# A change to a kernel

A Trainium2 kernel in Tile for eight cores. Each change is traced through the code before it is run; then its result is given, and at the end why.

## The inputs

From the reference program:

~~~python
kernel_name = 'mk_adaln_d1_jaxref_r8_43be52'
~~~

The reference program's inputs, by name, type and shape, before any split over the cores:

~~~text
L0_attn_x: bfloat16 [8, 512, 128]
L0_attn_Wq: bfloat16 [128, 1024]
L0_attn_Wk: bfloat16 [128, 1024]
L0_attn_Wv: bfloat16 [128, 1024]
L0_attn_Wo: bfloat16 [1024, 128]
L0_attn_bo: bfloat16 [128]
L0_ffn_Wqkv: bfloat16 [6, 128, 3072]
L0_ffn_q_scale: bfloat16 [6, 64]
L0_ffn_k_scale: bfloat16 [6, 64]
L0_ffn_Wo: bfloat16 [6, 1024, 128]
L0_ffn_ln_g: bfloat16 [6, 128]
L0_ffn_ln_b: bfloat16 [6, 128]
L0_ffn_W1: bfloat16 [6, 128, 682]
L0_ffn_b1: bfloat16 [6, 682]
L0_ffn_W2: bfloat16 [6, 341, 128]
L0_ffn_b2: bfloat16 [6, 128]
L0_c: bfloat16 [8, 128]
L0_wmod: bfloat16 [128, 768]
~~~

## The kernel

This version passes the check below.

~~~python
import math
import numpy as np
import ml_dtypes
import concourse.bass as bass
from concourse import mybir
BF = mybir.dt.bfloat16
F32 = mybir.dt.float32
I32 = mybir.dt.int32
ALU = mybir.AluOpType
AF = mybir.ActivationFunctionType
PSUM = bass.MemoryType.PSUM
T, C, H, D, W = 512, 128, 16, 64, 32
NB = T // 128
L = 6
HP = 300
HID = 341
CH = [(0, 128), (128, 128), (256, 85)]
EPS = 1e-5
def input_shard_spec():
    b = ("core_a", "core_b", "hbm")
    return {"L0_attn_x": (b, None, None), "L0_c": (b, None)}
def _rope_tables():
    half = np.arange(0, D, 2, dtype=np.float64)
    inv = 1.0 / 10000.0 ** (half / D)
    t = np.arange(T, dtype=np.float64)
    n = 256 if T == 256 else T
    fr = t[:, None] * inv[None, :]
    fr = np.concatenate([fr, fr], -1)
    base = (half + 0.4 * D) / (1.4 * D)
    power = (t - n // 2) / (W // 2)
    sc = base[None, :] ** power[:, None]
    sc = np.concatenate([sc, sc], -1)
    sgn = np.concatenate([-np.ones(D // 2), np.ones(D // 2)])[None, :]
    cos, sin = np.cos(fr), np.sin(fr) * sgn
    tab = np.stack([cos * sc, cos / sc, sin * sc, sin / sc], 1)
    tab = tab.reshape(NB, 128, 4, D).transpose(1, 0, 2, 3)
    return np.ascontiguousarray(tab.reshape(128, NB * 4 * D)).astype(np.float32)
def _const_bf():
    ident = np.eye(128)
    cen = np.eye(128) - 1.0 / 128
    avg = np.full((128, 128), 1.0 / 128)
    ones = np.ones((128, 128))
    sel = np.zeros((128, 2))
    sel[:64, 0] = 1
    sel[64:, 1] = 1
    p = np.arange(128)[:, None] % 64
    c = np.arange(96)[None, :]
    mask = np.tile(np.where((c >= p) & (c <= p + 32), 0.0, -1e30), (1, 4))
    dup = (np.arange(128)[None, :] % 64 == p).astype(float)
    cm = np.where(np.arange(128)[:, None] > np.arange(128)[None, :], -1e30, 0.0)
    m = np.concatenate([ident, cen, avg, ones, sel, dup, mask, cm], 1)
    return m.astype(np.float32).astype(ml_dtypes.bfloat16)
def kernel(tc, ins, outs):
    nc = tc.nc
    V, A, P, PE = nc.vector, nc.scalar, nc.gpsimd, nc.tensor
    cb_d = nc.inline_tensor(_const_bf(), name="cb_const")
    rope_d = nc.inline_tensor(_rope_tables(), name="rope_const")
    with tc.tile_pool(name="persist", bufs=1) as pp:
        cb = pp.tile([128, 128 * 6 + 2 + 384], BF, name="cb")
        ident, cen, avg, ones = (cb[:, 128 * i:128 * i + 128] for i in range(4))
        sel = cb[:, 512:514]
        dup = cb[:, 514:642]
        mask = cb[:, 642:1026]
        cmask = cb[:, 1026:1154]
        xin = pp.tile([128, NB, C], BF, name="xin")
        nc.scalar.dma_start(out=xin[:], in_=ins["L0_attn_x"][0].rearrange("(j p) d -> p j d", p=128))
        crow = pp.tile([1, 128], BF, name="crow")
        nc.sync.dma_start(out=crow[:], in_=ins["L0_c"][:, :])
        nc.sync.dma_start(out=cb[:], in_=cb_d[:, :])
        wmod = pp.tile([128, 768], BF, name="wmod")
        nc.scalar.dma_start(out=wmod[:], in_=ins["L0_wmod"][:, :])
        vec = pp.tile([32, 128], BF, name="vec")
        b1r = pp.tile([6, 2 * HID], BF, name="b1r")
        qsr = pp.tile([1, 2, L * D], BF, name="qsr")
        wo0 = pp.tile([128, 8, 128], BF, name="wo0")
        rope = pp.tile([128, NB, 4, D], F32, name="rope")
        V.memset(vec[:], 0.0)
        nc.gpsimd.dma_start(out=vec[0:6, :], in_=ins["L0_ffn_ln_g"][:, :])
        nc.gpsimd.dma_start(out=vec[6:12, :], in_=ins["L0_ffn_ln_b"][:, :])
        nc.gpsimd.dma_start(out=vec[12:18, :], in_=ins["L0_ffn_b2"][:, :])
        nc.gpsimd.dma_start(out=vec[18:19, :], in_=ins["L0_attn_bo"][:].unsqueeze(0))
        nc.gpsimd.dma_start(out=b1r[:], in_=ins["L0_ffn_b1"][:, :])
        nc.gpsimd.dma_start(out=qsr[:, 0], in_=ins["L0_ffn_q_scale"][:, :].rearrange("l d -> (l d)").unsqueeze(0))
        nc.gpsimd.dma_start(out=qsr[:, 1], in_=ins["L0_ffn_k_scale"][:, :].rearrange("l d -> (l d)").unsqueeze(0))
        wo, w1, w2 = [], [], []
        for l in range(L):
            wo.append(pp.tile([128, 8, 128], BF, name=f"wo{l}"))
            w1.append(pp.tile([128, 2 * HID], BF, name=f"w1{l}"))
            w2.append(pp.tile([128, 3, 128], BF, name=f"w2{l}"))
        def load_layer(l):
            nc.sync.dma_start(out=wo[l][:], in_=ins["L0_ffn_Wo"][l].rearrange("(k p) d -> p k d", p=128))
            nc.sync.dma_start(out=w1[l][:], in_=ins["L0_ffn_W1"][l])
            nc.sync.dma_start(out=w2[l][:, 0:2], in_=ins["L0_ffn_W2"][l][0:256, :].rearrange("(k p) d -> p k d", p=128))
            nc.sync.dma_start(out=w2[l][0:85, 2], in_=ins["L0_ffn_W2"][l][256:341, :])
        y = pp.tile([128, NB, C], BF, name="y")
        epst = pp.tile([128, 2], F32, name="epst")
        V.memset(epst[:, 0:1], EPS)
        V.memset(epst[:, 1:2], 10.0 * math.log(2.0))
        A.preload_act_table_set("natural_log_exp_and_others")
        vcol = pp.tile([128, 32], F32, name="vcol")
        vbf = pp.tile([128, 32], BF, name="vbf")
        b1c = pp.tile([128, L, 6], F32, name="b1c")
        b1p = pp.tile([128, L, 6], F32, name="b1p")
        mod = pp.tile([128, 8], F32, name="mod")
        scb = pp.tile([128, 2, 2, L, D], BF, name="scb")
        sg = pp.tile([128, 8], F32, name="sg")
        sgb = pp.tile([128, 2], BF, name="sgb")
        sgn = pp.tile([128, 2], F32, name="sgn")
        gab = pp.tile([128, 2], F32, name="gab")
        rec_all = pp.tile([128, L + 1, NB, 16], F32, name="rec_all")
        def body(safe, tag):
            with tc.tile_pool(name="ps" + tag, bufs=1, space=PSUM) as ps, \
                 tc.tile_pool(name="res" + tag, bufs=2) as res, \
                 tc.tile_pool(name="wk" + tag, bufs=2) as wk, \
                 tc.tile_pool(name="lay" + tag, bufs=2) as lay, \
                 tc.tile_pool(name="one" + tag, bufs=1) as one:
                def pj():
                    return ps.tile([128, 512], F32, name="pj", tag="pj", bufs=3)
                def tp():
                    return ps.tile([128, 1024], BF, name="tp", tag="ms", bufs=2)
                def sp():
                    return ps.tile([128, 2, 512], F32, name="sp", tag="sp", bufs=1)
                def op():
                    return ps.tile([128, 512], F32, name="op", tag="op", bufs=1)
                def ms():
                    return ps.tile([128, 512], F32, name="ms", tag="ms", bufs=2)
                vbuf, pbuf = [], []
                for i in range(6):
                    t = one.tile([128, 16, 65], BF, name=f"v{i}")
                    P.memset(t[:, :, 64:65], 1.0)
                    vbuf.append(t)
                for i in range(2):
                    pbuf.append(one.tile([128, 16, 256], BF, name=f"pb{i}"))
                def load_nle():
                    return A.preload_act_table_set("natural_log_exp_and_others")
                def layernorm(src_bf):
                    xc = ms()
                    PE.matmul(xc[:, 0:256], lhsT=cen, rhs=src_bf, start=True, stop=True)
                    sq = wk.tile([128, 256], BF, name="lnsq", tag="lnsq")
                    A.activation(sq[:], xc[:, 0:256], AF.Square)
                    PE.matmul(xc[:, 256:512], lhsT=avg, rhs=sq[:], start=True, stop=True)
                    ln = wk.tile([128, 256], F32, name="lnln", tag="lnln")
                    A.activation(ln[:], xc[:, 256:512], AF.Ln, bias=epst[:, 0:1])
                    A.activation(ln[:], ln[:], AF.Exp, scale=-0.5)
                    return xc, ln
                def make_xs(xf, xs, h):
                    a, b = 256 * h, 256 * h + 256
                    V.tensor_copy(xs[0:64, a:b], xf[0:64, a:b])
                    e = min(b, T - 1)
                    V.tensor_copy(xs[64:128, a + 1:e + 1], xf[64:128, a:e])
                def out_T(on, ot, jj):
                    pt = tp()
                    for p in range(8):
                        PE.transpose(pt[:, 128 * p:128 * p + 128], on[:, 128 * p:128 * p + 128], ident)
                    A.copy(ot[:, :, 128 * jj:128 * jj + 128], pt[:].rearrange("p (k t) -> p k t", k=8))
                def normalise(o, rec, on_ap):
                    o4 = o[:, 0:260].rearrange("p (i x) -> p i x", i=4)
                    V.reciprocal(rec, o4[:, :, 64])
                    V.tensor_tensor(on_ap, o4[:, :, 0:64], rec.unsqueeze(2).to_broadcast([128, 4, 64]), ALU.mult)
                S = {}
                wq0 = lay.tile([128, 3, 1024], BF, name="wq0", tag="wqkv")
                for i, nm in ((2, "Wv"), (0, "Wq"), (1, "Wk")):
                    nc.sync.dma_start(out=wq0[:, i], in_=ins["L0_attn_" + nm][:, :])
                if not safe:
                    nc.scalar.dma_start(out=wo0[:], in_=ins["L0_attn_Wo"][:, :].rearrange("(k p) d -> p k d", p=128))
                    nc.sync.dma_start(out=rope[:], in_=rope_d[:, :].rearrange("p (j k d) -> p j k d", j=NB, k=4))
                    for l in range(L):
                        load_layer(l)
                    pc = tp()
                    PE.transpose(pc[:, 0:1], crow[:], ident[0:1, 0:1])
                    V.tensor_scalar(sg[:, 0:1], pc[:, 0:1], -1.0, 87.0, ALU.mult, ALU.min)
                    V.tensor_copy(sg[:, 4:5], pc[:, 0:1])
                    A.activation(sg[:, 1:2], sg[:, 0:1], AF.Exp)
                    V.tensor_scalar(sg[:, 1:2], sg[:, 1:2], 1.0, None, ALU.add)
                    V.reciprocal(sg[:, 2:3], sg[:, 1:2])
                    V.tensor_tensor(sg[:, 3:4], sg[:, 2:3], sg[:, 4:5], ALU.mult)
                    V.tensor_copy(sgb[:, 0:1], sg[:, 3:4])
                    V.tensor_tensor(sgb[:, 1:2], sg[:, 3:4], sgb[:, 0:1], ALU.subtract)
                    pm = ms()
                    for k in range(6):
                        for i in range(2):
                            PE.matmul(pm[:, k:k + 1], lhsT=wmod[:, 128 * k:128 * k + 128], rhs=sgb[:, i:i + 1], start=(i == 0), stop=(i == 1))
                    m3 = mod[:, 0:6].rearrange("p (g k) -> p g k", k=3)
                    pm3 = pm[:, 0:6].rearrange("p (g k) -> p g k", k=3)
                    V.tensor_copy(m3[:, :, 0], pm3[:, :, 0])
                    V.tensor_scalar(m3[:, :, 1], pm3[:, :, 1], 1.0, None, ALU.add)
                    V.tensor_scalar(sgn[:], pm3[:, :, 2], 0.0, 2.0, ALU.is_ge, ALU.mult)
                    V.tensor_scalar(sgn[:], sgn[:], -1.0, None, ALU.add)
                    V.tensor_scalar(gab[:], pm3[:, :, 2], -1.0, 0.25, ALU.mult, ALU.max)
                    V.tensor_tensor(gab[:], pm3[:, :, 2], gab[:], ALU.max)
                    V.tensor_tensor(m3[:, :, 2], sgn[:], gab[:], ALU.mult)
                st = wk.tile([128, NB, 6], F32, name="st", bufs=1)
                mv = wk.tile([128, NB, 2], F32, name="mv", bufs=1)
                for j in range(NB):
                    V.bn_stats(st[:, j], xin[:, j])
                    V.bn_aggr(mv[:, j], st[:, j])
                r0 = wk.tile([128, NB], F32, name="r0", bufs=1)
                A.activation(r0[:], mv[:, :, 1], AF.Ln, bias=epst[:, 0:1])
                A.activation(r0[:], r0[:], AF.Exp, scale=-0.5)
                xn0 = wk.tile([128, NB, C], BF, name="xn0", tag="m1")
                ph = tp()
                for j in range(NB):
                    V.tensor_scalar(xn0[:, j], xin[:, j], mv[:, j, 0:1], r0[:, j:j + 1], ALU.subtract, ALU.mult)
                    PE.transpose(ph[:, 128 * j:128 * j + 128], xn0[:, j], ident)
                hT = wk.tile([128, T], BF, name="hT", tag="m1")
                V.tensor_scalar(hT[:], ph[:, 0:512], mod[:, 1:2], mod[:, 0:1], ALU.mult, ALU.add)
                xT = one.tile([128, T], BF, name="xT")
                qk0 = lay.tile([128, 2, 8, T], BF, name="qk0", tag="qkT")
                x1 = one.tile([128, T], F32, name="x1")
                x1b = one.tile([128, T], BF, name="x1b")
                def proj0(p):
                    for i in range(2):
                        b = pj()
                        PE.matmul(b[:], lhsT=wq0[:, i, 128 * p:128 * p + 128], rhs=hT[:], start=True, stop=True)
                        (A.copy if i else V.tensor_copy)(qk0[:, i, p], b[:])
                def v0(j):
                    for i in range(2):
                        b = pj()
                        PE.matmul(b[:], lhsT=hT[:, 128 * j:128 * j + 128], rhs=wq0[:, 2, 512 * i:512 * i + 512], start=True, stop=True)
                        (A.copy if i else V.tensor_copy)(vbuf[j][:, 8 * i:8 * i + 8, 0:64], b[:].rearrange("p (h d) -> p h d", d=64))
                def pair0(h, p):
                    if p == 0:
                        S["on", h] = wk.tile([128, 2, 1024], BF, name="on0", tag="t1")
                    e = wk.tile([128, 2, 896], BF, name="e0", tag=("t2", "qn")[p % 2])
                    q0 = 256 * h
                    ko = 512 * h
                    groups = [[(0, 0, 256), (1, 256, 256)]] * h + [[(2 * h, 0, 256), (2 * h + 1, 256, 128)]]
                    for gi_, grp in enumerate(groups):
                        diag = gi_ == h
                        if p % 2 == 0:
                            st_ = sp()
                            sb = [st_[:, 0], st_[:, 1]]
                        else:
                            sb = [pj()[:], pj()[:]]
                        n = grp[-1][1] + grp[-1][2]
                        for par in range(2):
                            if diag:
                                for (i, o, w_) in grp:
                                    PE.matmul(sb[par][:, o:o + 128], lhsT=ident, rhs=cmask, start=(o == 0), stop=False, skip_group_check=True)
                        for (i, o, w_) in grp:
                            for par in range(2):
                                r = 64 * par
                                qq = q0 + 256 - w_
                                PE.matmul(sb[par][:, o:o + w_], lhsT=qk0[r:r + 64, 1, p, 128 * i:128 * i + 128],
                                          rhs=qk0[r:r + 64, 0, p, qq:qq + w_], start=not diag, stop=True, skip_group_check=True)
                        eo = 512 * gi_
                        if p % 2 == 0:
                            A.activation(e[:, :, eo:eo + n], st_[:, :, 0:n], AF.Exp, scale=0.125)
                        else:
                            for par in range(2):
                                A.activation(e[:, par, eo:eo + n], sb[par][:, 0:n], AF.Exp, scale=0.125)
                    o = op()
                    for jj in range(2):
                        j = 2 * h + jj
                        for par in range(2):
                            for i in range(j + 1):
                                c = 256 * i + (128 * jj if i <= 2 * h else 0)
                                k = 65 * (2 * jj + par)
                                PE.matmul(o[:, k:k + 65], lhsT=e[:, par, c:c + 128], rhs=vbuf[i][:, 2 * p + par], start=(i == 0), stop=(i == j))
                    o4 = o[:, 0:260].rearrange("p (j a x) -> p j a x", j=2, a=2)
                    rec = rec_all[:, L, 2 * h:2 * h + 2, 2 * p:2 * p + 2]
                    V.reciprocal(rec, o4[:, :, :, 64])
                    V.tensor_tensor(S["on", h][:, :, 128 * p:128 * p + 128].rearrange("p j (a d) -> p j a d", a=2), o4[:, :, :, 0:64],
                                    rec.unsqueeze(3).to_broadcast([128, 2, 2, 64]), ALU.mult)
                    if p == 7:
                        S["ot0"] = wk.tile([128, 8, 256], BF, name="ot0", tag="ot")
                        for jj in range(2):
                            out_T(S["on", h][:, jj], S["ot0"], jj)
                def prep2():
                    pt = tp()
                    PE.transpose(pt[:, 0:32], vec[:], ident[0:32, 0:32])
                    V.tensor_copy(vcol[:], pt[:, 0:32])
                    V.tensor_copy(vbf[:], pt[:, 0:32])
                    pb = tp()
                    for k in range(6):
                        off, n = CH[k % 3]
                        off += HID * (k // 3)
                        PE.transpose(pb[0:n, 8 * k:8 * k + 6], b1r[:, off:off + n], ident[0:6, 0:6])
                    for k in range(6):
                        n = CH[k % 3][1]
                        V.tensor_copy(b1p[0:n, :, k], pb[0:n, 8 * k:8 * k + 6])
                    for i in range(2):
                        pq = pj()
                        PE.matmul(pq[:, 0:L * D], lhsT=ones[0:1, :], rhs=qsr[:, i], start=True, stop=True)
                        A.copy(scb[:, 0, i].rearrange("p l d -> p (l d)"), pq[:, 0:L * D])
                    for s_ in range(2):
                        P.tensor_copy(scb[:, 1, :, :, 32 * s_:32 * s_ + 32], scb[:, 0, :, :, 32 - 32 * s_:64 - 32 * s_])
                def tail0(h):
                    c0 = slice(256 * h, 256 * h + 256)
                    po = ms()
                    for k in range(8):
                        PE.matmul(po[:, 0:256], lhsT=wo0[:, k], rhs=S["ot0"][:, k], start=(k == 0), stop=(k == 7))
                    tmp = wk.tile([128, 256], F32, name="tmp0", tag="f1")
                    V.tensor_scalar(tmp[:], po[:, 0:256], vcol[:, 18:19], mod[:, 2:3], ALU.add, ALU.mult)
                    V.tensor_tensor(x1[:, c0], tmp[:], xT[:, c0], ALU.add)
                    V.tensor_copy(x1b[:, c0], x1[:, c0])
                    if h == 0:
                        S["xf", 0] = res.tile([128, T], F32, name="xf", tag="xf")
                        S["xs", 0] = res.tile([128, T], BF, name="xs", tag="xs")
                        V.memset(S["xs", 0][64:128, 0:1], 0.0)
                    xc, rs = layernorm(x1b[:, c0])
                    t = wk.tile([128, 256], F32, name="lnt", tag="f1")
                    V.tensor_tensor(t[:], xc[:, 0:256], rs[:], ALU.mult)
                    V.tensor_scalar(S["xf", 0][:, c0], t[:], mod[:, 4:5], mod[:, 3:4], ALU.mult, ALU.add)
                    make_xs(S["xf", 0], S["xs", 0], h)
                def setup(l):
                    tab = lay.tile([128, NB, 4, D], BF, name="tab")
                    for k in range(4):
                        P.tensor_tensor(tab[:, :, k], rope[:, :, k],
                                        scb[:, k // 2, k % 2, l].unsqueeze(1).to_broadcast([128, NB, D]), ALU.mult)
                    w = lay.tile([128, 3072], BF, name="wqkv", tag="wqkv")
                    nc.sync.dma_start(out=w[:], in_=ins["L0_ffn_Wqkv"][l])
                    S["tab", l], S["w", l] = tab, w
                    if safe:
                        return
                    pw = pj()
                    for k in range(6):
                        off, n = CH[k % 3]
                        off += HID * (k // 3)
                        PE.matmul(pw[0:n, k:k + 1], lhsT=w1[l][:, off:off + n], rhs=vbf[:, 6 + l:7 + l], start=True, stop=True)
                    for n, ks in ((128, (0, 1)), (128, (3, 4)), (85, (2,)), (85, (5,))):
                        sl = slice(ks[0], ks[-1] + 1)
                        V.tensor_tensor(b1c[0:n, l, sl], pw[0:n, sl], b1p[0:n, l, sl], ALU.add)
                    P.tensor_scalar(w1[l][:], w1[l][:], vcol[:, l:l + 1], 1.0, ALU.mult, ALU.mult)
                def norms(l, j):
                    tk = slice(128 * j, 128 * j + 128)
                    xs, w = S["xs", l], S["w", l]
                    rn = wk.tile([128, 32], F32, name="rn", bufs=3)
                    sqs = []
                    for g in range(4):
                        b = pj()
                        for k in range(4):
                            p = 4 * g + k
                            PE.matmul(b[:, 128 * k:128 * k + 128], lhsT=w[:, 128 * p:128 * p + 128], rhs=xs[:, tk], start=True, stop=True)
                        sq = wk.tile([128, 512], BF, name="sq", bufs=5)
                        A.activation(sq[:], b[:], AF.Square)
                        sqs.append(sq)
                    ss = pj()
                    for p in range(16):
                        PE.matmul(ss[:, 2 * p:2 * p + 2], lhsT=sqs[p // 4][:, 128 * (p % 4):128 * (p % 4) + 128], rhs=sel, start=True, stop=True)
                    lns = wk.tile([128, 32], F32, name="lns")
                    V.tensor_scalar(lns[:], ss[:, 0:32], 1e-24, None, ALU.max)
                    A.activation(lns[:], lns[:], AF.Ln, scale=float(2.0 ** 20))
                    A.activation(rn[:], lns[:], AF.Exp, scale=-0.5, bias=epst[:, 1:2])
                    S["rn", l, j] = rn
                def prep(l, j):
                    xs, w, tab = S["xs", l], S["w", l], S["tab", l]
                    tk = slice(128 * j, 128 * j + 128)
                    if j == 0:
                        S["qkT", l] = lay.tile([128, 16, T], BF, name="qkT", tag="qkT")
                    qkT = S["qkT", l]
                    rn = S["rn", l, j]
                    qn = wk.tile([128, 2048], BF, name="qn")
                    for i in range(4):
                        b = pj()
                        PE.matmul(b[:], lhsT=xs[:, tk], rhs=w[:, 512 * i:512 * i + 512], start=True, stop=True)
                        V.tensor_tensor(qn[:, 512 * i:512 * i + 512].rearrange("p (h d) -> p h d", d=64),
                                        b[:].rearrange("p (h d) -> p h d", d=64),
                                        rn[:, 8 * i:8 * i + 8].unsqueeze(2).to_broadcast([128, 8, 64]), ALU.mult)
                    vt = vbuf[((l + 1) * NB + j) % 6]
                    for i in range(2):
                        b = pj()
                        PE.matmul(b[:], lhsT=xs[:, tk], rhs=w[:, 2048 + 512 * i:2560 + 512 * i], start=True, stop=True)
                        A.copy(vt[:, 8 * i:8 * i + 8, 0:64], b[:].rearrange("p (h d) -> p h d", d=64))
                    t1 = wk.tile([128, 2048], BF, name="t1")
                    t2 = wk.tile([128, 2048], BF, name="t2", tag="t2")
                    for q in range(2):
                        cs = slice(1024 * q, 1024 * q + 1024)
                        qv = qn[:, cs].rearrange("p (h d) -> p h d", h=16)
                        V.tensor_tensor(t1[:, cs].rearrange("p (h d) -> p h d", h=16), qv,
                                        tab[:, j, q].unsqueeze(1).to_broadcast([128, 16, 64]), ALU.mult)
                        t2v = t2[:, cs].rearrange("p (h d) -> p h d", h=16)
                        for s in range(2):
                            V.tensor_tensor(t2v[:, :, 32 * s:32 * s + 32], qv[:, :, 32 - 32 * s:64 - 32 * s],
                                            tab[:, j, 2 + q, 32 * s:32 * s + 32].unsqueeze(1).to_broadcast([128, 16, 32]), ALU.mult)
                        for g in range(2):
                            b = pj()
                            for p in range(4):
                                c = 1024 * q + 512 * g + 128 * p
                                PE.matmul(b[:, 128 * p:128 * p + 128], lhsT=t1[:, c:c + 128], rhs=ident, start=True, stop=False)
                                PE.matmul(b[:, 128 * p:128 * p + 128], lhsT=t2[:, c:c + 128], rhs=ident, start=False, stop=True)
                            A.copy(qkT[:, 8 * q + 4 * g:8 * q + 4 * g + 4, tk], b[:].rearrange("p (k t) -> p k t", k=4))
                def attn(l, j):
                    qkT = S["qkT", l]
                    vt = vbuf[((l + 1) * NB + j) % 6]
                    vp = vbuf[((l + 1) * NB + j - 1) % 6]
                    pb = pbuf[j % 2]
                    on = wk.tile([128, 1024], BF, name="on", tag="on")
                    t0 = 128 * j
                    for g in range(2):
                        s = sp()
                        for par in range(2):
                            r = 64 * par
                            PE.matmul(s[:, par, 0:384], lhsT=dup[r:r + 64], rhs=mask[r:r + 64], start=True, stop=True)
                        for i in range(4):
                            for par in range(2):
                                r = 64 * par
                                p = 4 * g + i
                                o0 = 96 * i
                                qT, kT = qkT[r:r + 64, p], qkT[r:r + 64, 8 + p]
                                kw = dict(start=False, stop=True, skip_group_check=True)
                                PE.matmul(s[0:64, par, o0:o0 + 96], lhsT=kT[:, t0:t0 + 64], rhs=qT[:, t0:t0 + 96], **kw)
                                PE.matmul(s[64:128, par, o0:o0 + 64], lhsT=kT[:, t0 + 64:t0 + 128], rhs=qT[:, t0 + 64:t0 + 128], **kw)
                                if j:
                                    PE.matmul(s[64:128, par, o0 + 64:o0 + 96], lhsT=kT[:, t0 - 64:t0], rhs=qT[:, t0:t0 + 32], **kw)
                        e = wk.tile([128, 8, 96], BF, name="e", bufs=3)
                        A.activation(e[:].rearrange("p (a i) c -> p a (i c)", a=2), s[:, :, 0:384], AF.Exp, scale=8.0)
                        for q in range(2):
                            r = 64 * q
                            (V if q else P).tensor_copy(pb[r:r + 64, 8 * g:8 * g + 8, r:r + 96], e[r:r + 64])
                        for par in range(2):
                            o = op()
                            for i in range(4):
                                PE.matmul(o[:, 65 * i:65 * i + 65], lhsT=pb[:, 8 * g + 4 * par + i, 0:128], rhs=vt[:, 8 * g + 2 * i + par],
                                          start=(i == 0), stop=True, skip_group_check=True)
                            if j:
                                for i in range(4):
                                    PE.matmul(o[:, 65 * i:65 * i + 65], lhsT=pb[:, 8 * g + 4 * par + i, 128:256], rhs=vp[:, 8 * g + 2 * i + par],
                                              start=False, stop=True, skip_group_check=True)
                            normalise(o, rec_all[:, l, j, 8 * g + 4 * par:8 * g + 4 * par + 4],
                                      on[:, 512 * g:512 * g + 512].rearrange("p (i a d) -> p a i d", i=4, a=2)[:, par])
                    if j % 2 == 0:
                        S["ot", l, j // 2] = wk.tile([128, 8, 256], BF, name="ot", tag="ot")
                    out_T(on, S["ot", l, j // 2], j % 2)
                def tail(l, h):
                    with tc.high_priority(offset=HP):
                        tail_(l, h)
                def tail_(l, h):
                    c0 = slice(256 * h, 256 * h + 256)
                    if h == 0:
                        S["xa", l] = res.tile([128, T], F32, name="xa", tag="xa")
                        S["xas", l] = res.tile([128, T], BF, name="xas", tag="xas")
                        V.memset(S["xas", l][64:128, 0:1], 0.0)
                        S["xf", l + 1] = res.tile([128, T], F32, name="xf", tag="xf")
                        if l < L - 1:
                            S["xs", l + 1] = res.tile([128, T], BF, name="xs", tag="xs")
                            V.memset(S["xs", l + 1][64:128, 0:1], 0.0)
                    xa, xas, xf, xn_ = S["xa", l], S["xas", l], S["xf", l], S["xf", l + 1]
                    po = ms()
                    ot = S["ot", l, h]
                    for k in range(8):
                        PE.matmul(po[:, 0:256], lhsT=wo[l][:, k], rhs=ot[:, k], start=(k == 0), stop=(k == 7))
                    V.tensor_tensor(xa[:, c0], po[:, 0:256], xf[:, c0], ALU.add)
                    make_xs(xa, xas, h)
                    xc, rs = layernorm(xas[:, c0])
                    xn = wk.tile([128, 256], BF, name="xn")
                    V.tensor_tensor(xn[:], xc[:, 0:256], rs[:], ALU.mult)
                    gl = wk.tile([128, 3, 256], BF, name="gl")
                    hh = wk.tile([128, 3, 256], BF, name="hh")
                    ga, gb, va = ms(), ms(), pj()
                    gd = [ga[:, 0:256], ga[:, 256:512], gb[:, 0:256]]
                    vd = [va[:, 0:256], va[:, 256:512], gb[:, 256:512]]
                    for k in range(3):
                        off, n = CH[k]
                        gm = PE.matmul(gd[k][0:n], lhsT=w1[l][:, HID + off:HID + off + n], rhs=xn[:], start=True, stop=True)
                    for k in range(3):
                        off, n = CH[k]
                        PE.matmul(vd[k][0:n], lhsT=w1[l][:, off:off + n], rhs=xn[:], start=True, stop=True)
                    for k in range(3):
                        n = CH[k][1]
                        gi = A.activation(gl[0:n, k], gd[k][0:n], AF.Gelu, bias=b1c[0:n, l, 3 + k:4 + k])
                        if k == 0:
                            tc.add_manual_dep(gi.ins, gm.ins.name, mybir.DependencyInfo(mybir.DependencyClass.Sync, mybir.DependencyReason.DATA), reason="gelus together")
                        V.scalar_tensor_tensor(hh[0:n, k], vd[k][0:n], b1c[0:n, l, k:k + 1], gl[0:n, k], ALU.add, ALU.mult)
                    ld = load_nle()
                    tc.add_manual_dep(ld.ins, gi.ins.name, mybir.DependencyInfo(mybir.DependencyClass.NoSync, mybir.DependencyReason.DATA), reason="table")
                    po = ms()
                    for k in range(3):
                        n = CH[k][1]
                        PE.matmul(po[:, 0:256], lhsT=w2[l][0:n, k], rhs=hh[0:n, k], start=(k == 0), stop=(k == 2))
                    V.scalar_tensor_tensor(xn_[:, c0], po[:, 0:256], vcol[:, 12 + l:13 + l], xa[:, c0], ALU.add, ALU.add)
                    if l < L - 1:
                        make_xs(xn_, S["xs", l + 1], h)
                v0(0)
                v0(1)
                for p in range(8):
                    proj0(p)
                    pair0(0, p)
                if not safe:
                    prep2()
                setup(0)
                for t in pbuf:
                    P.memset(t[:], 0.0)
                px = tp()
                for j in range(NB):
                    PE.transpose(px[:, 128 * j:128 * j + 128], xin[:, j], ident)
                A.copy(xT[:], px[:, 0:512])
                tail0(0)
                v0(2)
                v0(3)
                pair0(1, 0)
                norms(0, 0)
                for p in range(1, 4):
                    pair0(1, p)
                prep(0, 0)
                for p in range(4, 8):
                    pair0(1, p)
                norms(0, 1)
                for l in range(L):
                    prep(l, 1)
                    if l == 0:
                        tail0(1)
                    else:
                        tail(l - 1, 1)
                    attn(l, 0)
                    norms(l, 2)
                    attn(l, 1)
                    prep(l, 2)
                    norms(l, 3)
                    tail(l, 0)
                    if l < L - 1:
                        setup(l + 1)
                    prep(l, 3)
                    if l < L - 1:
                        norms(l + 1, 0)
                    attn(l, 2)
                    if l < L - 1:
                        prep(l + 1, 0)
                        norms(l + 1, 1)
                    attn(l, 3)
                tail(L - 1, 1)
                yT = wk.tile([128, T], BF, name="yT", tag="m1")
                V.scalar_tensor_tensor(yT[:], S["xf", L][:], mod[:, 5:6], x1[:], ALU.mult, ALU.add)
                pt = tp()
                yv = yT[:].rearrange("c (p j) -> c j p", j=NB)
                for j in range(NB):
                    PE.transpose(pt[:, 128 * j:128 * j + 128], yv[:, j], ident)
                V.tensor_copy(y[:].rearrange("p j d -> p (j d)"), pt[:, 0:512])
        body(False, "a")
        every = pp.tile([128, 8, NB * C], BF, name="every")
        with tc.collective(replica_groups=[list(range(8))], shared_outs=[every[:]], sems=1) as cc:
            (recv,) = cc.sems
            cc.remote_dma_broadcast_einops(every[:], y[:].rearrange("p j d -> p (j d)"), remote_sem=recv, repeat="R p f -> S p R f")
            cc.wait_inc(recv, 16, acquire=[every[:]])
        nc.sync.dma_start(out=outs[0][:, :, :].rearrange("r (p j) d -> p r (j d)", j=NB), in_=every[:])
~~~

## The check

Each version is built for the chip and then run in the instruction-level simulator with its race detector on. The run must end, and the outputs must be finite and agree with the reference within bounds. A version can fail by a data race, a semaphore race, a deadlock, NaN or inf, wrong values, a read of memory that it has not written, or a refusal by the build. The simulator fills memory that was never written with NaN and refuses most reads of bytes that still belong to an earlier tile. Tile gives a tile its slot at its first write; tiles of one tag take their slots in the order in which the code first writes them, while other ready work may be reordered; a deadlock over slots is found when the kernel is built.

## Change 1, to the kernel above

~~~diff
--- before.py
+++ after.py
@@ -13,6 +13,7 @@
 NB = T // 128
 L = 6
 HP = 300
+LO = 1e-30
 HID = 341
 CH = [(0, 128), (128, 128), (256, 85)]
 EPS = 1e-5
@@ -48,7 +49,9 @@
     mask = np.tile(np.where((c >= p) & (c <= p + 32), 0.0, -1e30), (1, 4))
     dup = (np.arange(128)[None, :] % 64 == p).astype(float)
     cm = np.where(np.arange(128)[:, None] > np.arange(128)[None, :], -1e30, 0.0)
-    m = np.concatenate([ident, cen, avg, ones, sel, dup, mask, cm], 1)
+    qi, ci = np.arange(128)[:, None], np.arange(256)[None, :]
+    nm = np.where((ci >= qi + 96) & (ci <= qi + 128), 0.0, -1e30)
+    m = np.concatenate([ident, cen, avg, ones, sel, dup, mask, cm, cm.T, nm], 1)
     return m.astype(np.float32).astype(ml_dtypes.bfloat16)
 def kernel(tc, ins, outs):
     nc = tc.nc
@@ -56,32 +59,27 @@
     cb_d = nc.inline_tensor(_const_bf(), name="cb_const")
     rope_d = nc.inline_tensor(_rope_tables(), name="rope_const")
     with tc.tile_pool(name="persist", bufs=1) as pp:
-        cb = pp.tile([128, 128 * 6 + 2 + 384], BF, name="cb")
+        cb = pp.tile([128, 128 * 9 + 2 + 384], BF, name="cb")
         ident, cen, avg, ones = (cb[:, 128 * i:128 * i + 128] for i in range(4))
         sel = cb[:, 512:514]
         dup = cb[:, 514:642]
         mask = cb[:, 642:1026]
         cmask = cb[:, 1026:1154]
+        cmask_n = cb[:, 1154:1282]
+        nmask = cb[:, 1282:1538]
         xin = pp.tile([128, NB, C], BF, name="xin")
         nc.scalar.dma_start(out=xin[:], in_=ins["L0_attn_x"][0].rearrange("(j p) d -> p j d", p=128))
         crow = pp.tile([1, 128], BF, name="crow")
         nc.sync.dma_start(out=crow[:], in_=ins["L0_c"][:, :])
         nc.sync.dma_start(out=cb[:], in_=cb_d[:, :])
-        wmod = pp.tile([128, 768], BF, name="wmod")
-        nc.scalar.dma_start(out=wmod[:], in_=ins["L0_wmod"][:, :])
         vec = pp.tile([32, 128], BF, name="vec")
-        b1r = pp.tile([6, 2 * HID], BF, name="b1r")
-        qsr = pp.tile([1, 2, L * D], BF, name="qsr")
-        wo0 = pp.tile([128, 8, 128], BF, name="wo0")
+        wo0 = pp.tile([128, 8, 128], BF, name="wo_attn")
         rope = pp.tile([128, NB, 4, D], F32, name="rope")
         V.memset(vec[:], 0.0)
         nc.gpsimd.dma_start(out=vec[0:6, :], in_=ins["L0_ffn_ln_g"][:, :])
         nc.gpsimd.dma_start(out=vec[6:12, :], in_=ins["L0_ffn_ln_b"][:, :])
         nc.gpsimd.dma_start(out=vec[12:18, :], in_=ins["L0_ffn_b2"][:, :])
         nc.gpsimd.dma_start(out=vec[18:19, :], in_=ins["L0_attn_bo"][:].unsqueeze(0))
-        nc.gpsimd.dma_start(out=b1r[:], in_=ins["L0_ffn_b1"][:, :])
-        nc.gpsimd.dma_start(out=qsr[:, 0], in_=ins["L0_ffn_q_scale"][:, :].rearrange("l d -> (l d)").unsqueeze(0))
-        nc.gpsimd.dma_start(out=qsr[:, 1], in_=ins["L0_ffn_k_scale"][:, :].rearrange("l d -> (l d)").unsqueeze(0))
         wo, w1, w2 = [], [], []
         for l in range(L):
             wo.append(pp.tile([128, 8, 128], BF, name=f"wo{l}"))
@@ -157,11 +155,32 @@
                     o4 = o[:, 0:260].rearrange("p (i x) -> p i x", i=4)
                     V.reciprocal(rec, o4[:, :, 64])
                     V.tensor_tensor(on_ap, o4[:, :, 0:64], rec.unsqueeze(2).to_broadcast([128, 4, 64]), ALU.mult)
+                def safe_softmax(q_ap, k_ap, n, mask_ap, scale, dsts):
+                    s = ms()
+                    mw = mask_ap.shape[1]
+                    PE.matmul(s[:, 0:n], lhsT=q_ap, rhs=k_ap, start=True, stop=False, skip_group_check=True)
+                    PE.matmul(s[:, n - mw:n], lhsT=ident, rhs=mask_ap, start=False, stop=True, skip_group_check=True)
+                    m = wk.tile([128, 2], F32, name="smax")
+                    V.tensor_reduce(m[:, 0:1], s[:, 0:n], mybir.AxisListType.X, ALU.max)
+                    V.tensor_scalar(m[:, 1:2], m[:, 0:1], -scale, None, ALU.mult)
+                    pn = wk.tile([128, 512], BF, name="pn", tag="sq", bufs=5)
+                    A.activation(pn[:, 0:n], s[:, 0:n], AF.Exp, bias=m[:, 1:2], scale=scale)
+                    pt = tp()
+                    for i, d in enumerate(dsts):
+                        PE.transpose(pt[:, 128 * i:128 * i + 128], pn[:, 128 * i:128 * i + 128], ident)
+                        V.tensor_copy(d, pt[:, 128 * i:128 * i + 128])
                 S = {}
                 wq0 = lay.tile([128, 3, 1024], BF, name="wq0", tag="wqkv")
                 for i, nm in ((2, "Wv"), (0, "Wq"), (1, "Wk")):
                     nc.sync.dma_start(out=wq0[:, i], in_=ins["L0_attn_" + nm][:, :])
                 if not safe:
+                    wmod = wk.tile([128, 768], BF, name="wmod", tag="gl")
+                    nc.scalar.dma_start(out=wmod[:], in_=ins["L0_wmod"][:, :])
+                    b1r = wk.tile([6, 2 * HID], BF, name="b1r", tag="hh")
+                    qsr = wk.tile([1, 2, L * D], BF, name="qsr", tag="hh")
+                    nc.gpsimd.dma_start(out=b1r[:], in_=ins["L0_ffn_b1"][:, :])
+                    nc.gpsimd.dma_start(out=qsr[:, 0], in_=ins["L0_ffn_q_scale"][:, :].rearrange("l d -> (l d)").unsqueeze(0))
+                    nc.gpsimd.dma_start(out=qsr[:, 1], in_=ins["L0_ffn_k_scale"][:, :].rearrange("l d -> (l d)").unsqueeze(0))
                     nc.scalar.dma_start(out=wo0[:], in_=ins["L0_attn_Wo"][:, :].rearrange("(k p) d -> p k d", p=128))
                     nc.sync.dma_start(out=rope[:], in_=rope_d[:, :].rearrange("p (j k d) -> p j k d", j=NB, k=4))
                     for l in range(L):
@@ -224,31 +243,39 @@
                     e = wk.tile([128, 2, 896], BF, name="e0", tag=("t2", "qn")[p % 2])
                     q0 = 256 * h
                     ko = 512 * h
-                    groups = [[(0, 0, 256), (1, 256, 256)]] * h + [[(2 * h, 0, 256), (2 * h + 1, 256, 128)]]
-                    for gi_, grp in enumerate(groups):
-                        diag = gi_ == h
-                        if p % 2 == 0:
-                            st_ = sp()
-                            sb = [st_[:, 0], st_[:, 1]]
-                        else:
-                            sb = [pj()[:], pj()[:]]
-                        n = grp[-1][1] + grp[-1][2]
+                    if safe:
                         for par in range(2):
-                            if diag:
-                                for (i, o, w_) in grp:
-                                    PE.matmul(sb[par][:, o:o + 128], lhsT=ident, rhs=cmask, start=(o == 0), stop=False, skip_group_check=True)
-                        for (i, o, w_) in grp:
+                            r = 64 * par
+                            for jj in range(2):
+                                j = 2 * h + jj
+                                safe_softmax(qk0[r:r + 64, 0, p, 128 * j:128 * j + 128], qk0[r:r + 64, 1, p, 0:128 * j + 128], 128 * j + 128, cmask_n, 0.125,
+                                             [e[:, par, 256 * i + (128 * jj if i <= 2 * h else 0):][:, 0:128] for i in range(j + 1)])
+                    else:
+                        groups = [[(0, 0, 256), (1, 256, 256)]] * h + [[(2 * h, 0, 256), (2 * h + 1, 256, 128)]]
+                        for gi_, grp in enumerate(groups):
+                            diag = gi_ == h
+                            if p % 2 == 0:
+                                st_ = sp()
+                                sb = [st_[:, 0], st_[:, 1]]
+                            else:
+                                sb = [pj()[:], pj()[:]]
+                            n = grp[-1][1] + grp[-1][2]
                             for par in range(2):
-                                r = 64 * par
-                                qq = q0 + 256 - w_
-                                PE.matmul(sb[par][:, o:o + w_], lhsT=qk0[r:r + 64, 1, p, 128 * i:128 * i + 128],
-                                          rhs=qk0[r:r + 64, 0, p, qq:qq + w_], start=not diag, stop=True, skip_group_check=True)
-                        eo = 512 * gi_
-                        if p % 2 == 0:
-                            A.activation(e[:, :, eo:eo + n], st_[:, :, 0:n], AF.Exp, scale=0.125)
-                        else:
-                            for par in range(2):
-                                A.activation(e[:, par, eo:eo + n], sb[par][:, 0:n], AF.Exp, scale=0.125)
+                                if diag:
+                                    for (i, o, w_) in grp:
+                                        PE.matmul(sb[par][:, o:o + 128], lhsT=ident, rhs=cmask, start=(o == 0), stop=False, skip_group_check=True)
+                            for (i, o, w_) in grp:
+                                for par in range(2):
+                                    r = 64 * par
+                                    qq = q0 + 256 - w_
+                                    PE.matmul(sb[par][:, o:o + w_], lhsT=qk0[r:r + 64, 1, p, 128 * i:128 * i + 128],
+                                              rhs=qk0[r:r + 64, 0, p, qq:qq + w_], start=not diag, stop=True, skip_group_check=True)
+                            eo = 512 * gi_
+                            if p % 2 == 0:
+                                A.activation(e[:, :, eo:eo + n], st_[:, :, 0:n], AF.Exp, scale=0.125)
+                            else:
+                                for par in range(2):
+                                    A.activation(e[:, par, eo:eo + n], sb[par][:, 0:n], AF.Exp, scale=0.125)
                     o = op()
                     for jj in range(2):
                         j = 2 * h + jj
@@ -388,26 +415,37 @@
                     on = wk.tile([128, 1024], BF, name="on", tag="on")
                     t0 = 128 * j
                     for g in range(2):
-                        s = sp()
-                        for par in range(2):
-                            r = 64 * par
-                            PE.matmul(s[:, par, 0:384], lhsT=dup[r:r + 64], rhs=mask[r:r + 64], start=True, stop=True)
-                        for i in range(4):
+                        if safe:
+                            for i in range(4):
+                                for par in range(2):
+                                    r = 64 * par
+                                    p = 4 * g + i
+                                    c = 8 * g + 4 * par + i
+                                    k0 = t0 - 128 if j else 0
+                                    safe_softmax(qkT[r:r + 64, p, t0:t0 + 128], qkT[r:r + 64, 8 + p, k0:t0 + 128], t0 + 128 - k0,
+                                                 nmask if j else nmask[:, 128:256], 8.0,
+                                                 [pb[:, c, 128:256], pb[:, c, 0:128]] if j else [pb[:, c, 0:128]])
+                        else:
+                            s = sp()
                             for par in range(2):
                                 r = 64 * par
-                                p = 4 * g + i
-                                o0 = 96 * i
-                                qT, kT = qkT[r:r + 64, p], qkT[r:r + 64, 8 + p]
-                                kw = dict(start=False, stop=True, skip_group_check=True)
-                                PE.matmul(s[0:64, par, o0:o0 + 96], lhsT=kT[:, t0:t0 + 64], rhs=qT[:, t0:t0 + 96], **kw)
-                                PE.matmul(s[64:128, par, o0:o0 + 64], lhsT=kT[:, t0 + 64:t0 + 128], rhs=qT[:, t0 + 64:t0 + 128], **kw)
-                                if j:
-                                    PE.matmul(s[64:128, par, o0 + 64:o0 + 96], lhsT=kT[:, t0 - 64:t0], rhs=qT[:, t0:t0 + 32], **kw)
-                        e = wk.tile([128, 8, 96], BF, name="e", bufs=3)
-                        A.activation(e[:].rearrange("p (a i) c -> p a (i c)", a=2), s[:, :, 0:384], AF.Exp, scale=8.0)
-                        for q in range(2):
-                            r = 64 * q
-                            (V if q else P).tensor_copy(pb[r:r + 64, 8 * g:8 * g + 8, r:r + 96], e[r:r + 64])
+                                PE.matmul(s[:, par, 0:384], lhsT=dup[r:r + 64], rhs=mask[r:r + 64], start=True, stop=True)
+                            for i in range(4):
+                                for par in range(2):
+                                    r = 64 * par
+                                    p = 4 * g + i
+                                    o0 = 96 * i
+                                    qT, kT = qkT[r:r + 64, p], qkT[r:r + 64, 8 + p]
+                                    kw = dict(start=False, stop=True, skip_group_check=True)
+                                    PE.matmul(s[0:64, par, o0:o0 + 96], lhsT=kT[:, t0:t0 + 64], rhs=qT[:, t0:t0 + 96], **kw)
+                                    PE.matmul(s[64:128, par, o0:o0 + 64], lhsT=kT[:, t0 + 64:t0 + 128], rhs=qT[:, t0 + 64:t0 + 128], **kw)
+                                    if j:
+                                        PE.matmul(s[64:128, par, o0 + 64:o0 + 96], lhsT=kT[:, t0 - 64:t0], rhs=qT[:, t0:t0 + 32], **kw)
+                            e = wk.tile([128, 8, 96], BF, name="e", bufs=3)
+                            A.activation(e[:].rearrange("p (a i) c -> p a (i c)", a=2), s[:, :, 0:384], AF.Exp, scale=8.0)
+                            for q in range(2):
+                                r = 64 * q
+                                (V if q else P).tensor_copy(pb[r:r + 64, 8 * g:8 * g + 8, r:r + 96], e[r:r + 64])
                         for par in range(2):
                             o = op()
                             for i in range(4):
@@ -527,6 +565,23 @@
                     PE.transpose(pt[:, 128 * j:128 * j + 128], yv[:, j], ident)
                 V.tensor_copy(y[:].rearrange("p j d -> p (j d)"), pt[:, 0:512])
         body(False, "a")
+        with tc.tile_pool(name="chk_ps", bufs=1, space=PSUM) as ps, tc.tile_pool(name="chk", bufs=1) as sb:
+            NR = (L + 1) * NB * 16
+            ra = rec_all[:].rearrange("p l j h -> p (l j h)")
+            ok = sb.tile([128, NR], F32, name="ok")
+            okr = sb.tile([128, 1], F32, name="okr")
+            okb = sb.tile([128, 1], BF, name="okb")
+            V.tensor_scalar(ok[:], ra, LO, None, ALU.is_ge)
+            V.scalar_tensor_tensor(ok[:], ra, 1e30, ok[:], ALU.is_le, ALU.mult)
+            V.tensor_reduce(okr[:], ok[:], mybir.AxisListType.X, ALU.min)
+            V.tensor_copy(okb[:], okr[:])
+            pk = ps.tile([1, 1], F32, name="pk")
+            PE.matmul(pk[:], lhsT=okb[:], rhs=ones[:, 0:1], start=True, stop=True)
+            oki = sb.tile([1, 1], I32, name="oki")
+            V.tensor_copy(oki[:], pk[:])
+            good = nc.values_load(oki[:], min_val=0, max_val=128)
+        with tc.If(good < 128):
+            body(True, "b")
         every = pp.tile([128, 8, NB * C], BF, name="every")
         with tc.collective(replica_groups=[list(range(8))], shared_outs=[every[:]], sems=1) as cc:
             (recv,) = cc.sems
~~~

### Trace

1. The hunks, in diff order.
 - `LO = 1e-30` is new.
 - `_const_bf` gains `cm.T` (128 columns) and `nm` (256 columns). `cb` widens and gains the views `cmask_n` and `nmask`.
 - `wmod`, `b1r` and `qsr` leave the persistent pool. Under `if not safe` they become `wk` tiles with tags `gl`, `hh`, `hh`, and their DMAs move with them.
 - `wo0` is renamed `wo_attn`.
 - `safe_softmax` is new. It uses `ms()`, `tp()`, `smax`, and `pn` under tag `sq`.
 - `pair0` and `attn` get `if safe` branches; the old code moves under `else`.
 - After `body(False, "a")` a check reads `rec_all`, loads a register, and guards `body(True, "b")` with `tc.If(good < 128)`.

2. Constant widths: 4·128 + 2 + 128 + 384 + 128 + 128 + 256 = 1538. The tile is 128·9 + 2 + 384 = 1538. `cmask` keeps 1026:1154, `cmask_n` is 1154:1282 and `nmask` is 1282:1538. The DMA `cb[:] <- cb_d` has matching shapes, so this closes.

3. SBUF space per partition, padded to 32 bytes.
 - Persistent: `cb` 3104, `xin` 1024, `crow` 256, `vec` 256, `wo_attn` 2048, `rope` 4096, six `wo` 12288, six `w1` 8256, six `w2` 4608, `y` 1024, `scb` 3072, `rec_all` 1792, `every` 8192, and small tiles 704. The sum is 50720.
 - `res` is 12288 and `lay` is 12288 + 4096 + 32768 = 49152. `one` is 12480 + 16384 + 4096 = 32960.
 - `wk`, counting the tags of both bodies together: 1024 + 2048 + 160 + 2048 + 8192·4 (`t1`, `t2`, `qn`, `ot`) + 2048 + 384 + 5120 + 256 + 4096 + 4608 + 1024 + 3072 + 3072 + 64 = 61792.
 - The total, so counted, is 206912, an upper bound for either body. The Trainium skill's SBUF page gives about 208 KiB usable, which is 212992. Against the previous version the change is +768 (`cb`), +2048 (`wo_attn`), +64 (`smax`) and −4448 (the three moved tiles), so the footprint shrinks. Body "b" opens its pools after those of body "a" close, so the two do not add.

4. Can the moved tiles block their tags? `wmod` needs 1536 bytes, and a `gl` slot is 3·256·2 = 1536. `b1r` needs 1364 and `qsr` 1536, and an `hh` slot is 1536. With two buffers, `b1r` and `qsr` take both `hh` slots. Their last readers are the transposes and `rhs=qsr[:, i]` in `prep2()`, which body "a" calls before `setup(0)`. The first `hh` in `tail_` is written later, in `tail(0, 0)`. `wmod` is last read by the `pm` matmuls near the start, before any `gl`. All releases precede the later claims in code order. In body "b", `prep2` is guarded by `if not safe`, so the closure never meets an undefined `b1r`.

5. The rename. Before, `wo0` and `wo[0]` both had the name `wo0` in a pool with `bufs=1`. If the default tag follows that name, the two shared one slot and the attention weights were lost once layer 0 loaded. Now `wo_attn` has its own slot, so body "b" can read it in `tail0`. Body "a" loses a wait and gains none. `w1[l]` is scaled once, because `setup` returns early when safe.

6. Fast path of body "a": are the `else` branches the removed lines, re-indented? The groups, `st_`/`sb`, mask matmuls, scores and `A.activation` are identical, as are the `dup`/`mask` seed, the three score matmuls, `e` and the two copies in `attn`. Results with `safe` false are unchanged.

7. Does the check read any unwritten byte of `rec_all`? Layers 0 to 5 write `8 * g + 4 * par : +4`, giving 0..15 for each j of 0..3. Index `L` is written by `2 * h:2 * h + 2, 2 * p:2 * p + 2`, with h 0..1 and p 0..7, giving all 4·16 entries. That is 7·4·16 = 448 = `NR`, all written. The view `p (l j h)` is contiguous.

8. Check arithmetic. `ok` is (ra ≥ 1e-30), then (ra ≤ 1e30)·ok; the in-place operand has the same addresses and order. `tensor_reduce` with min along X gives [128,1], then a bf16 copy of 0 or 1. The matmul has `okb` [128,1] as stationary and `ones[:, 0:1]` as moving, with output [1,1]. It sums at most 128, exact in fp32, and the copy gives int32 128. `pk` needs one bank. Body "a" held 3 (`pj`) + 2 (`ms`) + 2 (`sp`) + 1 (`op`) = 8, but its PSUM pool has closed. VectorE reads PSUM and writes SBUF, which is legal. `values_load` bounds 0..128 include 128, and `good < 128` is the form that `tc.If` takes.

9. Is the branch taken? Each `rec` is the reciprocal of a softmax sum. The layer scores use normalised q and k, and the previous version gave accurate finite values through the same sums. A sum beyond 1e30 or below 1e-30 is not expected there, so `good` should be 128 and body "b" skipped. `y` then holds body "a"'s result.

10. If it were taken, is body "b" right? For layer 0, j=3, n is 512, one fp32 bank. `cmask_n[q,k]` is −1e30 for k > q, added at columns 384:512. The max is subtracted through `bias=m[:, 1:2]`, scale 0.125. The destinations for h=1, j=3 are i=0: 128, i=1: 384, i=2: 640, i=3: 768, the same `c` that the `o` matmuls read; the last ends at 896. For j=2 they are 0, 256, 512. No column is read unwritten.

11. Layers: with j=1, keys run from t0−128, n=256. `nmask` allows q+96 ≤ ci ≤ q+128, that is q−32 ≤ k ≤ q, the original window. The first transpose goes to `pb[:, c, 128:256]`, used with `vp`; the second to 0:128, used with `vt`. For j=0, `nmask[:, 128:256]` gives the same window, and only 0:128 is written and read. `c = 8g+4par+i` matches the reader.

12. Build of body "b", which happens whether or not it runs: `s` and `pt` alternate in the two `ms` slots. `s` is released by the Exp and `pt` by the copies. `pn` takes one of five `sq` slots, while `norms` holds four until `ss`, whose inputs do not need a later `pn`. `e` slots in `t2` and `qn` are freed by earlier `op` matmuls or `prep`. Program order is feasible, so no slot cycle appears. The transpose writes bf16 from bf16. The PE write next to a VectorE copy in the same `pt` bank is a collision hazard by the Trainium skill's PSUM page, but the dependency tracking by bank serialises it. q and k start on the same partition r.

13. Conditional and ordering. `y`, read by the broadcast, is a tracked tile written in body "a" and possibly inside the If; dependencies cover both. The collective lies outside the If, so every core reaches it, whichever way it branched. The activation table at the end of body "a" is reloaded by `load_nle`, and body "b" starts with Ln and Exp from that set.

14. Weighing: no fault was found. The riskiest new access is the register read of `oki` that steers the large If. It closes with `V.tensor_copy(oki[:], pk[:])` before `values_load`, and with full coverage of `rec_all`. What remains is a builder objection to the conditional body or to an argument form. The forecast is a pass.

Verdict before the run: it passes the check (chance of passing: 85 in 100).

### Result

The version passed the check.

## Why change 1 passed

A near version deadlocked:

~~~text
concourse.bass_interp.DeadlockException: Deadlock detected!
Tile xs_2584 (needed by I-2585, InstMemset from kernel.py::475) is waiting for a slot of tag 'xs' (without tag= or offset=, a tile's tag is its name) of pool 'resa' (bufs=2); all of that tag's slots are held by xs_1558, xs_586.
Tile xas_3607 (needed by I-3608, InstMemset from kernel.py::471) is waiting for a slot of tag 'xas' (without tag= or offset=, a tile's tag is its name) of pool 'resa' (bufs=2); all of that tag's slots are held by xas_1555, xas_2581.
[cut]
~~~

From that version to this one:

~~~diff
--- before.py
+++ after.py
@@ -73,10 +73,6 @@
         nc.sync.dma_start(out=crow[:], in_=ins["L0_c"][:, :])
         nc.sync.dma_start(out=cb[:], in_=cb_d[:, :])
-        wmod = pp.tile([128, 768], BF, name="wmod")
-        nc.scalar.dma_start(out=wmod[:], in_=ins["L0_wmod"][:, :])
         vec = pp.tile([32, 128], BF, name="vec")
-        b1r = pp.tile([6, 2 * HID], BF, name="b1r")
-        qsr = pp.tile([1, 2, L * D], BF, name="qsr")
-        wo0 = pp.tile([128, 8, 128], BF, name="wo0")
+        wo0 = pp.tile([128, 8, 128], BF, name="wo_attn")
         rope = pp.tile([128, NB, 4, D], F32, name="rope")
         V.memset(vec[:], 0.0)
@@ -85,7 +81,4 @@
         nc.gpsimd.dma_start(out=vec[12:18, :], in_=ins["L0_ffn_b2"][:, :])
         nc.gpsimd.dma_start(out=vec[18:19, :], in_=ins["L0_attn_bo"][:].unsqueeze(0))
-        nc.gpsimd.dma_start(out=b1r[:], in_=ins["L0_ffn_b1"][:, :])
-        nc.gpsimd.dma_start(out=qsr[:, 0], in_=ins["L0_ffn_q_scale"][:, :].rearrange("l d -> (l d)").unsqueeze(0))
-        nc.gpsimd.dma_start(out=qsr[:, 1], in_=ins["L0_ffn_k_scale"][:, :].rearrange("l d -> (l d)").unsqueeze(0))
         wo, w1, w2 = [], [], []
         for l in range(L):
@@ -182,4 +175,11 @@
                     nc.sync.dma_start(out=wq0[:, i], in_=ins["L0_attn_" + nm][:, :])
                 if not safe:
+                    wmod = wk.tile([128, 768], BF, name="wmod", tag="gl")
+                    nc.scalar.dma_start(out=wmod[:], in_=ins["L0_wmod"][:, :])
+                    b1r = wk.tile([6, 2 * HID], BF, name="b1r", tag="hh")
+                    qsr = wk.tile([1, 2, L * D], BF, name="qsr", tag="hh")
+                    nc.gpsimd.dma_start(out=b1r[:], in_=ins["L0_ffn_b1"][:, :])
+                    nc.gpsimd.dma_start(out=qsr[:, 0], in_=ins["L0_ffn_q_scale"][:, :].rearrange("l d -> (l d)").unsqueeze(0))
+                    nc.gpsimd.dma_start(out=qsr[:, 1], in_=ins["L0_ffn_k_scale"][:, :].rearrange("l d -> (l d)").unsqueeze(0))
                     nc.scalar.dma_start(out=wo0[:], in_=ins["L0_attn_Wo"][:, :].rearrange("(k p) d -> p k d", p=128))
                     nc.sync.dma_start(out=rope[:], in_=rope_d[:, :].rearrange("p (j k d) -> p j k d", j=NB, k=4))
~~~

The place most likely to break is slot ownership in pool `persist` (`bufs=1`). The near version kept `wo0 = pp.tile(..., name="wo0")`, while the loop makes `name=f"wo{l}"`, which is also `wo0` at l=0. The message states the rule: without `tag=` or `offset=`, a tile's tag is its name. So the two tiles shared one slot.

In the kernel before the change this was harmless. The attention weights are last read in `tail0(1)`, before `tail(0, 0)` needs `wo[0]`, so layer 0's load only waited.

The new `body(True, "b")` calls `tail0` again and reads `wo0`, and the load is under `if not safe`. The attention tile therefore cannot be released before its last read in body "b", yet body "a" needs `wo[0]` in that slot for `tail(0, 0)`. That is a cycle.

The printed part of the message names only `xs` and `xas`. Their holders `xas_1555` and `xas_2581` fit layers 0 and 1, whose tails could not finish. The blocked claim of `wo[0]` is not in the printed part; it follows from the shared name, `bufs=1` and the read in body "b".

`name="wo_attn"` gives the attention weights their own slot. In the near version `wmod`, `b1r` and `qsr` had names of their own and were read only in body "a", so they made no such wait. Moved, they take `gl` and `hh` slots, and their last reads come before `tail(0, 0)` first claims those tags, so they add none. They free 4448 bytes against the extra 2048.

On a chip. No chip run of this version is shown, and a pass in the simulator leaves that open.

The trace in hindsight. The forecast was right. Step 5 decided it by seeing the shared name, but drew the wrong consequence. Its "the attention weights were lost once layer 0 loaded" is false: the second tile waits for the first one's release, so the load could not happen while a reader remained. With body "b" reading `wo0`, the outcome was a deadlock, not lost data.

The step 3 sums recount to 206912.

Step 9 rests on a guess about the data. The pass settles the build, including slots for both bodies, and the output. It does not show which way the `If` went, so the arithmetic of body "b" in steps 10 and 11 may be not run.

To carry over. When a kernel body is emitted a second time and rereads a persistent tile, check whether any other tile of that pool has the same name or tag, because the late read keeps the slot from a tile that the first body needs.
